# A change to a kernel

A Trainium2 kernel in Tile for eight cores. Each change is traced through the code before it is run; then its result is given, and at the end why.

## The inputs

From the reference program:

~~~python
kernel_name = 'mk_seq_preln_d1_jaxref_r8_8e1583'
~~~

The reference program's inputs, by name, type and shape, before any split over the cores:

~~~text
L0_attn_x: bfloat16 [16, 256, 128]
L0_attn_Wq: bfloat16 [128, 128]
L0_attn_bq: bfloat16 [128]
L0_attn_Wk: bfloat16 [128, 128]
L0_attn_bk: bfloat16 [128]
L0_attn_Wv: bfloat16 [128, 128]
L0_attn_bv: bfloat16 [128]
L0_attn_Wo: bfloat16 [128, 128]
L0_attn_bo: bfloat16 [128]
L0_ffn_Wg: bfloat16 [128, 8]
L0_ffn_Ws1: bfloat16 [128, 256]
L0_ffn_Ws3: bfloat16 [128, 256]
L0_ffn_Ws2: bfloat16 [256, 128]
L0_ffn_We1: bfloat16 [8, 128, 256]
L0_ffn_We3: bfloat16 [8, 128, 256]
L0_ffn_We2: bfloat16 [8, 256, 128]
~~~

## The kernel

This version passes the check below.

~~~python
import numpy as np
from concourse import mybir
BF = mybir.dt.bfloat16
HF = mybir.dt.float16
F32 = mybir.dt.float32
ACT = mybir.ActivationFunctionType
OP = mybir.AluOpType
ET = mybir.EngineType
H, DH, S, D, FF, E = 16, 8, 256, 128, 256, 8
SCALE = 1.0 / float(np.sqrt(DH))
def input_shard_spec():
    return {"L0_attn_x": (("core_a", "core_b", "hbm"), None, None)}
def _constants():
    p = np.arange(128)
    t = np.arange(2)
    pos = (2 * p[None, :] + t[:, None]).reshape(-1).astype(np.float32)
    inv = (1.0 / 10000.0 ** (np.arange(0, DH, 2, dtype=np.float32) / DH)).astype(np.float32)
    pair = (p % 8) // 2
    freq = np.where(pair % 2 == 0, inv[0], inv[2]).astype(np.float32)
    ang = freq[:, None] * pos[None, :]
    sign = np.where(p % 2 == 0, -1.0, 1.0).astype(np.float32)
    mask = np.zeros((128, 4), np.float32)
    mask[p, (p % 32) // 8] = 1.0
    return np.concatenate([np.eye(128, dtype=np.float32), mask, np.cos(ang), np.sin(ang) * sign[:, None]],
                          axis=1).astype(np.float16)
def kernel(tc, ins, outs):
    nc = tc.nc
    V, A, G, T, SP = nc.vector, nc.scalar, nc.gpsimd, nc.tensor, nc.sync
    x = ins["L0_attn_x"]
    out = outs[0]
    cb_d = nc.inline_tensor(_constants(), name="cb_tab")
    with tc.sbuf_pool(name="const", bufs=1) as cp, tc.sbuf_pool(name="work", bufs=2) as wp, \
            tc.psum_pool(name="pM", bufs=2) as pM, tc.psum_pool(name="pA", bufs=1) as pA:
        order_ = tc.manual_schedule(engines={ET.PE, ET.Activation, ET.DVE, ET.Pool, ET.SP})
        order_.__enter__()
        xs = cp.tile([128, 2, 2, 128], BF, name="xs")
        cb = cp.tile([128, 132], HF, name="cb")
        rope = cp.tile([128, 2, 256], HF, name="rope")
        W = {n: cp.tile([128, 128], BF, name="W" + n) for n in "qkvo"}
        brow = cp.tile([128, 4, 128], BF, name="brow")
        Wg = cp.tile([128, 8], BF, name="Wg")
        W1 = cp.tile([128, 9, 256], BF, name="W1")
        W3 = cp.tile([128, 9, 256], BF, name="W3")
        W2 = cp.tile([128, 9, 2, 128], BF, name="W2")
        def ldx(s):
            SP.dma_start(out=xs[:, s], in_=x[s, :, :].rearrange("(p t) d -> p t d", t=2))
        def ldw(n):
            SP.dma_start(out=W[n][:], in_=ins["L0_attn_W" + n][:, :])
        ldx(0)
        SP.dma_start(out=cb[:], in_=cb_d[:, 0:132])
        ldw("k")
        ldw("q")
        SP.dma_start(out=rope[:].rearrange("p a b -> p (a b)"), in_=cb_d[:, 132:644])
        ldw("v")
        ldx(1)
        ident = cb[:, 0:128]
        warm = cp.tile([128, 128], BF, name="warm")
        tiny = cp.tile([128, 4], F32, name="tiny")
        eps = cp.tile([128, 1], F32, name="eps")
        ones = cp.tile([128, 256], HF, name="ones")
        mhalf = cp.tile([128, 2], F32, name="mhalf")
        va = cp.tile([128, 2, 2, 16, 9], HF, name="va")
        mask = cp.tile([128, 4, 256], HF, name="mask")
        Wsw = {n: cp.tile([128, 128], BF, name="Wsw" + n) for n in "kq"}
        bsw = cp.tile([128, 2, 128], BF, name="bsw")
        G.memset(brow[:, 0:2], 0.0)
        V.memset(brow[:, 2:4], 0.0)
        for i, n in enumerate("kq"):
            G.dma_start(out=brow[0:1, i], in_=ins["L0_attn_b" + n][:].unsqueeze(0))
        SP.dma_start(out=brow[0:1, 2], in_=ins["L0_attn_bv"][:].unsqueeze(0))
        ldw("o")
        SP.dma_start(out=brow[0:1, 3], in_=ins["L0_attn_bo"][:].unsqueeze(0))
        SP.dma_start(out=Wg[:], in_=ins["L0_ffn_Wg"][:, :])
        SP.dma_start(out=W1[:, 8], in_=ins["L0_ffn_Ws1"][:, :])
        SP.dma_start(out=W3[:, 8], in_=ins["L0_ffn_Ws3"][:, :])
        SP.dma_start(out=W2[:, 8], in_=ins["L0_ffn_Ws2"][:, :].rearrange("(p c) d -> p c d", c=2))
        for h in range(2):
            es = slice(4 * h, 4 * h + 4)
            SP.dma_start(out=W1[:, es], in_=ins["L0_ffn_We1"][es].rearrange("e d f -> d e f"))
            SP.dma_start(out=W3[:, es], in_=ins["L0_ffn_We3"][es].rearrange("e d f -> d e f"))
            SP.dma_start(out=W2[:, es], in_=ins["L0_ffn_We2"][es].rearrange("e (p c) d -> p e c d", c=2))
        V.memset(warm[:], 0.0)
        V.memset(tiny[:], 1.0)
        V.memset(eps[:], 1e-5)
        V.memset(bsw[:], 0.0)
        V.memset(ones[:], 1.0)
        V.memset(mhalf[:], -0.5)
        V.memset(va[:, :, :, :, 8], 1.0)
        A.activation(tiny[:, 2:3], tiny[:, 0:1], ACT.Sqrt)
        def swap_w(n, eng):
            d2 = Wsw[n][:].rearrange("p (a b) -> p a b", b=2)
            s2 = W[n][:].rearrange("p (a b) -> p a b", b=2)
            for b in range(2):
                eng.tensor_copy(d2[:, :, b], s2[:, :, 1 - b])
        bd = bsw[0:1].rearrange("p i (a b) -> p i a b", b=2)
        bs = brow[0:1, 0:2].rearrange("p i (a b) -> p i a b", b=2)
        for b in range(2):
            G.tensor_copy(bd[:, :, :, b], bs[:, :, :, 1 - b])
        swap_w("k", G)
        G.tensor_copy(mask[:], cb[:, 128:132].unsqueeze(2).to_broadcast([128, 4, 256]))
        def pm(name="pm"):
            return pM.tile([128, 512], F32, name="pm")
        warm4 = warm[:].unsqueeze(1).to_broadcast([128, 4, 128])
        gt = [cp.tile([128, 2, 16], F32, name="gt%d" % s) for s in range(2)]
        rp = [cp.tile([128, 2, 8], F32, name="rp%d" % s) for s in range(2)]
        def warmup(n):
            wps = pm()
            for _ in range(n):
                T.matmul(wps[:], warm[:], warm4, start=True, stop=True)
        warmup(6)
        acc = [pA.tile([128, 512], F32, name="acc%d" % s) for s in range(2)]
        xn = [cp.tile([128, 2, 128], HF, name="xn%d" % s) for s in range(2)]
        xnT = [cp.tile([128, 256], HF, name="xnT%d" % s) for s in range(2)]
        rot = {n: [cp.tile([128, 256], HF, name="rot%s%d" % (n, s)) for s in range(2)] for n in "kq"}
        qz = [cp.tile([128, 16, 256], HF, name="qz%d" % s) for s in range(2)]
        V.memset(qz[0][:, 0:4], 0.0)
        mv1 = [cp.tile([128, 2, 2], F32, name="mv1%d" % s) for s in range(2)]
        rs1 = [cp.tile([128, 2], F32, name="rs1%d" % s) for s in range(2)]
        def stats1(s):
            mv, rs = mv1[s], rs1[s]
            st = wp.tile([128, 2, 6], F32, name="st1")
            for t in range(2):
                V.bn_stats(st[:, t], xs[:, s, t])
            for t in range(2):
                V.bn_aggr(mv[:, t], st[:, t])
            if s == 0:
                sd = wp.tile([128, 2], F32, name="sd")
                A.activation(sd[:], mv[:, :, 1], ACT.Sqrt, bias=eps[:])
                A.activation(tiny[:, 3:4], tiny[:, 0:1], ACT.Exp)
                V.reciprocal(rs[:], sd[:])
            else:
                ve = wp.tile([128, 2], F32, name="ve")
                V.tensor_scalar(ve[:], mv[:, :, 1], 1e-5, None, OP.add)
                G.tensor_tensor(rs[:], ve[:], mhalf[:], OP.pow)
        def norm1(s):
            for t in range(2):
                V.tensor_scalar(xn[s][:, t], xs[:, s, t], mv1[s][:, t, 0:1], rs1[s][:, t:t + 1], OP.subtract, OP.mult)
        def trans(src, dst, eng=None):
            p = pm()
            pb = p[:].bitcast(HF)
            for t in range(2):
                T.transpose(pb[:, t * 128:(t + 1) * 128], src(t), ident)
            if eng is A:
                A.copy(dst[:], pb[:, 0:256])
            else:
                V.tensor_copy(dst[:], pb[:, 0:256])
        def xT(s):
            trans(lambda t: xn[s][:, t], xnT[s])
        pp = {}
        def proj_b(n):
            i = "kq".index(n)
            p = pp[n, 0] = acc[1 - i]
            T.matmul(p[:, 0:256], brow[:, i], ones[:], start=True, stop=False, skip_group_check=True)
        def proj_s(n):
            T.matmul(pp[n, 0][:, 256:512], bsw[:, "kq".index(n)], ones[:], start=False, stop=False,
                     skip_group_check=True)
        def proj_w(n, s):
            if s:
                pp[n, s] = pm()
            p = pp[n, s]
            T.matmul(p[:, 0:256], W[n][:], xnT[s][:], start=bool(s), stop=True, skip_group_check=True)
            T.matmul(p[:, 256:512], Wsw[n][:], xnT[s][:], start=False, stop=True, skip_group_check=True)
        bcol = cp.tile([128, 4], F32, name="bcol")
        bvc = cp.tile([128, 1], BF, name="bvc")
        bo2 = cp.tile([128, 128], HF, name="bo2")
        G.memset(bo2[:], 0.0)
        def bias_cols():
            p = pm()
            rows = [brow[:, 0], bsw[:, 0], brow[:, 1], bsw[:, 1], brow[:, 2]]
            for j, r in enumerate(rows):
                T.matmul(p[:, j:j + 1], r, ones[:, 0:1], start=(j == 0), stop=True, skip_group_check=True)
            V.tensor_copy(bcol[:], p[:, 0:4])
            V.tensor_copy(bvc[:], p[:, 4:5])
        def bias_out():
            p = pm()
            T.matmul(p[0:1, 0:128], bvc[:], W["o"][:], start=True, stop=False, skip_group_check=True)
            T.matmul(p[0:1, 0:128], ones[:, 0:1], brow[:, 3], start=False, stop=True, skip_group_check=True)
            V.tensor_copy(bo2[0:1], p[0:1, 0:128])
        rr = {}
        kc = cp.tile([128, 512], HF, name="kc")
        def ropem(n, s, a, b):
            if (n, s) not in rr:
                rr[n, s] = wp.tile([128, 2, 256], HF, name="r")
            r = rr[n, s]
            if s:
                for h in range(2):
                    V.scalar_tensor_tensor(r[:, h, a:b], pp[n, s][:, 256 * h + a:256 * h + b],
                                           bcol[:, 2 * "kq".index(n) + h:2 * "kq".index(n) + h + 1],
                                           rope[:, h, a:b], OP.add, OP.mult)
                return
            pv_ = (kc if n == "k" else pp[n, s])[:].rearrange("p (h c) -> p h c", h=2)
            V.tensor_tensor(r[:, :, a:b], pv_[:, :, a:b], rope[:, :, a:b], OP.mult)
        def ropea(n, s, a, b):
            r = rr[n, s]
            V.tensor_tensor(rot[n][s][:, a:b], r[:, 0, a:b], r[:, 1, a:b], OP.add)
        def qgroup(s, g, a=0, n=4, eng=None):
            r = slice(32 * g, 32 * g + 32)
            (eng or V).tensor_tensor(qz[s][r, 4 * g + a:4 * g + a + n],
                                     rot["q"][s][r].unsqueeze(1).to_broadcast([32, n, 256]), mask[r, a:a + n], OP.mult)
        def vproj(s, eng=None):
            p = pm()
            for t in range(2):
                o = p[:, t * 128:(t + 1) * 128]
                T.matmul(o, xnT[s][:, t * 128:(t + 1) * 128], W["v"][:], start=(t == 0), stop=True,
                         skip_group_check=True)
            (A.copy if eng is A else V.tensor_copy)(
                va[:, s, :, :, 0:8], p[:, 0:256].rearrange("p (t h e) -> p t h e", t=2, h=16))
        oT = [cp.tile([128, 256], HF, name="oT%d" % s) for s in range(2)]
        xn2T = [cp.tile([128, 256], HF, name="xn2T%d" % s) for s in range(2)]
        xw = [cp.tile([128, 9, 256], BF, name="xw%d" % s) for s in range(2)]
        o_ = [cp.tile([128, 2, 16, 8], HF, name="o%d" % s) for s in range(2)]
        xn2 = [cp.tile([128, 2, 128], HF, name="xn2%d" % s) for s in range(2)]
        w = [cp.tile([128, 2, 8], HF, name="w%d" % s) for s in range(2)]
        wT = [cp.tile([16, 128], HF, name="wT%d" % s) for s in range(2)]
        wd = [nc.dram_tensor("wd%d" % s, [16, 128], HF) for s in range(2)]
        wB = [cp.tile([128, 2, 8, 128], HF, name="wB%d" % s) for s in range(2)]
        outsb = cp.tile([128, 2, 2, 128], BF, name="outsb")
        every = [cp.tile([128, 8, n], BF, name="every%d" % i) for i, n in enumerate((256, 128, 128))]
        pv = [acc[s][:, 0:288].rearrange("p (t h e) -> p t h e", t=2, h=16) for s in range(2)]
        st2 = {}
        def resid(p, s, t, first, stop):
            T.matmul(p, ident, xs[:, s, t], start=first, stop=False, skip_group_check=True)
            T.matmul(p, ones[:, 0:128], bo2[:], start=False, stop=False, skip_group_check=True)
            T.matmul(p, oT[s][:, t * 128:(t + 1) * 128], W["o"][:], start=False, stop=stop, skip_group_check=True)
        def m_rec(s):
            rc = wp.tile([128, 2, 16], F32, name="rc")
            V.reciprocal(rc[:], pv[s][:, :, :, 8])
            st2["rc", s] = rc
        def m_norm(s):
            rc = st2["rc", s]
            V.tensor_tensor(o_[s][:], pv[s][:, :, :, 0:8], rc[:].unsqueeze(3).to_broadcast([128, 2, 16, 8]),
                            OP.mult)
        def m_oT(s, eng=None):
            trans(lambda t: o_[s][:, t].rearrange("p h e -> p (h e)"), oT[s], eng)
        y_ = {}
        def m_wo(s):
            if s == 0:
                y_["all"] = pA.tile([128, 2, 2, 128], F32, name="acc0")
            y_[s] = y_["all"][:, s]
            for t in range(2):
                resid(y_[s][:, t], s, t, s + t == 0, True)
        def m_stats(s):
            p = y_[s].rearrange("p t d -> p (t d)")
            mv = wp.tile([128, 2, 2], F32, name="mv2")
            st = wp.tile([128, 2, 6], F32, name="st2")
            for t in range(2):
                V.bn_stats(st[:, t], p[:, t * 128:(t + 1) * 128])
            for t in range(2):
                V.bn_aggr(mv[:, t], st[:, t])
            ve = wp.tile([128, 2], F32, name="ve")
            V.tensor_scalar(ve[:], mv[:, :, 1], 1e-5, None, OP.add)
            rs = wp.tile([128, 2], F32, name="rs2")
            G.tensor_tensor(rs[:], ve[:], mhalf[:], OP.pow)
            st2["mv", s] = (mv, rs)
        def m_xn2(s):
            p = y_[s].rearrange("p t d -> p (t d)")
            mv, rs = st2["mv", s]
            if s == 1:
                nm = wp.tile([128, 2], F32, name="nm")
                V.scalar_tensor_tensor(nm[:], mv[:, :, 0], -1.0, rs[:], OP.mult, OP.mult)
                for t in range(2):
                    A.activation(xn2[s][:, t], p[:, t * 128:(t + 1) * 128], ACT.Identity, bias=nm[:, t:t + 1],
                                 scale=rs[:, t:t + 1])
                return
            for t in range(2):
                V.tensor_scalar(xn2[s][:, t], p[:, t * 128:(t + 1) * 128], mv[:, t, 0:1], rs[:, t:t + 1],
                                OP.subtract, OP.mult)
        def m_x2T(s, eng=None):
            trans(lambda t: xn2[s][:, t], xn2T[s], eng)
            V.tensor_scalar(xw[s][:, 8], xn2T[s][:], 1.0 / 3.0, None, OP.mult)
        def m_gate(s):
            pg = pm()
            for t in range(2):
                T.matmul(pg[:, t * 8:(t + 1) * 8], xn2T[s][:, t * 128:(t + 1) * 128], Wg[:],
                         start=(t == 0), stop=True, skip_group_check=True)
            st2["g", s] = pg
        def m_top2(s):
            m_top2a(s)
            m_top2b(s)
            m_top2c(s)
        def m_top2a(s):
            pg = st2["g", s]
            g8 = gt[s][:, :, 0:8]
            if s == 0:
                eg = wp.tile([128, 16], F32, name="eg")
                A.activation(eg[:], pg[:, 0:16], ACT.Exp, scale=-1.0)
                e1 = wp.tile([128, 16], F32, name="e1")
                V.tensor_scalar(e1[:], eg[:], 1.0, None, OP.add)
                V.reciprocal(g8, e1[:].rearrange("p (t e) -> p t e", t=2))
            else:
                z0 = wp.tile([128, 16], F32, name="z0")
                V.tensor_scalar(z0[:], pg[:, 0:16], 1e-20, None, OP.is_lt)
                z = wp.tile([128, 16], F32, name="eg")
                V.scalar_tensor_tensor(z[:], pg[:, 0:16], -1e-20, z0[:], OP.is_gt, OP.mult)
                x1 = wp.tile([128, 16], F32, name="e1")
                V.scalar_tensor_tensor(x1[:], z[:], 2e-20, pg[:, 0:16], OP.mult, OP.add)
                sg = wp.tile([128, 16], F32, name="sg")
                A.activation(sg[:], x1[:], ACT.Silu)
                st2["x", s] = (sg, x1)
        def m_top2b(s):
            g8 = gt[s][:, :, 0:8]
            if s == 1:
                sg, x1 = st2["x", s]
                rx = wp.tile([128, 16], F32, name="rx")
                V.reciprocal(rx[:], x1[:])
                V.tensor_tensor(g8, sg[:].rearrange("p (t e) -> p t e", t=2),
                                rx[:].rearrange("p (t e) -> p t e", t=2), OP.mult)
            m8 = wp.tile([128, 2, 8], F32, name="m8")
            for t in range(2):
                V.max(m8[:, t], gt[s][:, t, 0:8])
            st2["m", s] = m8
        def m_top2c(s):
            g8 = gt[s][:, :, 0:8]
            m8 = st2["m", s]
            V.tensor_copy(rp[s][:, :, 0:2], m8[:, :, 0:2])
            den = wp.tile([128, 2], F32, name="den")
            V.tensor_tensor(den[:], m8[:, :, 0], m8[:, :, 1], OP.add)
            rep = wp.tile([128, 2, 16], F32, name="rep")
            for t in range(2):
                V.match_replace(rep[:, t], rp[s][:, t], gt[s][:, t], 0.0)
            df = wp.tile([128, 2, 8], F32, name="df")
            V.tensor_tensor(df[:], g8, rep[:, :, 0:8], OP.subtract)
            rd = wp.tile([128, 2], F32, name="rd")
            V.reciprocal(rd[:], den[:])
            V.scalar_tensor_tensor(w[s][:], df[:], 1.0 / 3.0, rd[:].unsqueeze(2).to_broadcast([128, 2, 8]),
                                   OP.mult, OP.mult)
        def m_wT(s):
            p = pm()
            pb = p[:].bitcast(HF)
            T.transpose(pb[0:16, 0:128], w[s][:].rearrange("p t e -> p (t e)"), ident)
            V.tensor_copy(wT[s][:], pb[0:16, 0:128])
            SP.dma_start(out=wd[s][:, :], in_=wT[s][:])
            SP.dma_start(out=wB[s][:].rearrange("p t e n -> p (t e n)"),
                         in_=wd[s][:, :].flatten().unsqueeze(0).to_broadcast([128, 2048]))
        def x_pool(s, e0, e1, eng):
            for t in range(2):
                eng.tensor_tensor(xw[s][:, e0:e1, t * 128:(t + 1) * 128], wB[s][:, t, e0:e1],
                                  xn2T[s][:, t * 128:(t + 1) * 128].unsqueeze(1).to_broadcast([128, e1 - e0, 128]),
                                  OP.mult)
        def m_xw(s, ep):
            pw = (pM if ep == 0 else pA).tile([128, 2, 256], F32, name="pm" if ep == 0 else "acc1")
            for ei in range(2):
                for t in range(2):
                    e = 2 * ep + ei
                    T.matmul(pw[:, ei, t * 128:(t + 1) * 128], w[s][:, t, e:e + 1].to_broadcast([128, 128]),
                             ident, start=True, stop=True, skip_group_check=True)
            V.tensor_tensor(xw[s][:, 2 * ep:2 * ep + 2], pw[:],
                            xn2T[s][:].unsqueeze(1).to_broadcast([128, 2, 256]), OP.mult)
        def m_xq(s, t, e0):
            pw = (pM if e0 == 0 else pA).tile([128, 4, 128], F32, name="pm" if e0 == 0 else "acc1")
            for ei in range(4):
                T.matmul(pw[:, ei], w[s][:, t, e0 + ei:e0 + ei + 1].to_broadcast([128, 128]), ident,
                         start=True, stop=True, skip_group_check=True)
            n = slice(t * 128, (t + 1) * 128)
            V.tensor_tensor(xw[s][:, e0:e0 + 4, n], pw[:], xn2T[s][:, n].unsqueeze(1).to_broadcast([128, 4, 128]),
                            OP.mult)
        stats1(0)
        norm1(0)
        proj_b("k")
        proj_b("q")
        warmup(1)
        xT(0)
        swap_w("q", V)
        G.memset(qz[0][:, 4:8], 0.0)
        stats1(1)
        for g in range(2, 4):
            G.memset(qz[0][:, 4 * g:4 * g + 4], 0.0)
        for g in range(4):
            G.memset(qz[1][:, 4 * g:4 * g + 4], 0.0)
        for s in range(2):
            for i in range(8):
                G.memset(gt[s][:, :, 8 + i:9 + i], -1.0 - i)
                if i < 6:
                    G.memset(rp[s][:, :, 2 + i:3 + i], -1.0 - i)
        proj_s("k")
        proj_s("q")
        warmup(1)
        proj_w("k", 0)
        proj_w("q", 0)
        A.copy(kc[:], pp["k", 0][:])
        ropem("q", 0, 0, 256)
        ropem("k", 0, 0, 128)
        ropea("q", 0, 0, 256)
        ropea("k", 0, 0, 128)
        qgroup(0, 0, 0, 2)
        qgroup(0, 0, 2, 2)
        ropem("k", 0, 128, 256)
        ropea("k", 0, 128, 256)
        qgroup(0, 1)
        norm1(1)
        qgroup(0, 2)
        vproj(0, A)
        warmup(5)
        units = [(s, kt, list(range(4 * g, 4 * g + 4))) for s in range(2) for g in range(4) for kt in range(2)]
        with tc.psum_pool(name="pS", bufs=2) as pS:
            ps_ = {}
            pe_ = {}
            def score(i):
                s, kt, hs = units[i]
                ps = pS.tile([128, 4, 256], F32, name="ps")
                ks = slice(kt * 128, (kt + 1) * 128)
                for a in range(2):
                    h = hs[2 * a]
                    T.matmul(ps[:, 2 * a:2 * a + 2], rot["k"][s][:, ks], qz[s][:, h:h + 2], start=True, stop=True)
                ps_[i] = ps
            def expo(i):
                pe = wp.tile([128, 4, 256], BF, name="pe", bufs=3)
                for a in (0, 2) if i == 0 else (0,):
                    b = a + 2 if i == 0 else 4
                    A.activation(pe[:, a:b], ps_[i][:, a:b], ACT.Exp, scale=SCALE)
                pe_[i] = pe
            def pvmm(i):
                s, kt, hs = units[i]
                for a, h in enumerate(hs):
                    for qt in range(2):
                        T.matmul(pv[s][:, qt, h], pe_[i][:, a, qt * 128:(qt + 1) * 128],
                                 va[:, s, kt, h], start=(i % 8 == 0 and a + qt == 0),
                                 stop=(kt == 1), skip_group_check=True)
            pre = {}
            extra = {
                0: [lambda: xT(1), bias_cols, lambda: qgroup(0, 3)],
                1: [lambda: proj_w("k", 1), lambda: ropem("k", 1, 0, 256), lambda: ropea("k", 1, 0, 256)],
                2: [lambda: proj_w("q", 1), lambda: ropem("q", 1, 0, 256), lambda: ropea("q", 1, 0, 256)],
                3: [lambda: vproj(1), lambda: qgroup(1, 0), lambda: qgroup(1, 2, eng=G)],
                4: [bias_out, lambda: qgroup(1, 1)],
                8: [lambda: m_rec(0), lambda: m_norm(0)],
                9: [lambda: m_oT(0), lambda: qgroup(1, 3)],
                10: [lambda: m_wo(0), lambda: m_stats(0)],
                11: [lambda: m_xn2(0)],
                13: [lambda: m_x2T(0)],
                14: [lambda: m_gate(0), lambda: warmup(2)],
                15: [lambda: m_top2(0)],
            }
            score(0)
            score(1)
            for i in range(16):
                expo(i)
                for f in pre.get(i, ()):
                    f()
                if i + 2 < 16:
                    score(i + 2)
                if i > 0:
                    pvmm(i - 1)
                for f in extra.get(i, ()):
                    f()
            pvmm(15)
        A.activation(tiny[:, 2:3], tiny[:, 0:1], ACT.Silu)
        order_.__exit__(None, None, None)
        order_ = tc.manual_schedule(engines={ET.Pool, ET.SP})
        order_.__enter__()
        order = [(0, 0, 256, (e,)) for e in (8, 0, 1, 2, 3, 4, 5, 6, 7)]
        order += [(1, 0, 256, (8,))]
        for t in range(2):
            order += [(1, t * 128, 128, es) for es in ((0, 1), (2, 3), (4, 5), (6, 7))]
        NU = len(order)
        h1_, h3_, h_ = {}, {}, {}
        with tc.psum_pool(name="pH", bufs=2) as pH:
            def fill(i, Wt, src, name):
                s, n0, nt, es = order[i]
                p = pH.tile([128, 512], F32, name=name)
                v = p[:, 0:len(es) * 2 * nt].rearrange("p (e c n) -> p e c n", e=len(es), c=2)
                for ei, e in enumerate(es):
                    for c in range(2):
                        T.matmul(v[:, ei, c], Wt[:, e].rearrange("p (m c) -> p c m", c=2)[:, c],
                                 src(s, e)[:, n0:n0 + nt], start=True, stop=True, skip_group_check=True)
                return p
            def fill1(i):
                h1_[i] = fill(i, W1, lambda s, e: xn2T[s], "h1")
            def fill3(i):
                h3_[i] = fill(i, W3, lambda s, e: xw[s][:, e], "h3")
            def act(i):
                s, n0, nt, es = order[i]
                n = len(es) * 2 * nt
                sl = wp.tile([128, 512], BF, name="sl", bufs=3)
                A.activation(sl[:, 0:n], h1_[i][:, 0:n], ACT.Silu)
                h = wp.tile([128, 512], BF, name="h", bufs=3)
                src = h3_[i]
                if i in (3, 5, 7, 10, 12):
                    src = wp.tile([128, 512], BF, name="h3c")
                    A.copy(src[:, 0:n], h3_[i][:, 0:n])
                V.tensor_tensor(h[:, 0:n], src[:, 0:n], sl[:, 0:n], OP.mult)
                h_[i] = h[:, 0:n].rearrange("p (e c n) -> p e c n", e=len(es), c=2)
            def ymm(i):
                s, n0, nt, es = order[i]
                for t in range(nt // 128):
                    tt = n0 // 128 + t
                    for ei, e in enumerate(es):
                        for c in range(2):
                            T.matmul(y_[s][:, tt], h_[i][:, ei, c, t * 128:(t + 1) * 128], W2[:, e, c],
                                     start=False, stop=(e == 7 and c == 1), skip_group_check=True)
            def send(k):
                s, t0, nt = ((0, 0, 2), (1, 0, 1), (1, 1, 1))[k]
                A.copy(outsb[:, s, t0:t0 + nt], y_[s][:, t0:t0 + nt])
                with tc.collective(replica_groups=[list(range(8))], shared_outs=[every[k][:]], sems=1) as cc:
                    (recv,) = cc.sems
                    inc = cc.remote_dma_broadcast_einops(
                        every[k][:], outsb[:, s, t0:t0 + nt].rearrange("p t d -> p (t d)"), remote_sem=recv,
                        repeat="R p f -> S p R f")
                    cc.wait_inc(recv, inc, acquire=[every[k][:]])
                o = out[:, :, :].rearrange("(r s) (p t) d -> s p r t d", s=2, t=2)[s]
                SP.dma_start(out=o[:, :, t0:t0 + nt], in_=every[k][:].rearrange("p r (t d) -> p r t d", t=nt))
            hb = {
                0: [lambda: m_xw(0, 1)],
                1: [lambda: m_xw(0, 2)],
                6: [lambda: m_xq(1, 0, 0)],
                8: [lambda: m_xq(1, 0, 4)],
                9: [lambda: send(0)],
                10: [lambda: m_xq(1, 1, 0)],
                12: [lambda: m_xq(1, 1, 4)],
                14: [lambda: send(1)],
            }
            m_rec(1)
            m_norm(1)
            m_oT(1, A)
            m_xw(0, 0)
            m_wo(1)
            m_stats(1)
            m_wT(0)
            m_xn2(1)
            m_x2T(1, A)
            m_gate(1)
            m_top2(1)
            x_pool(0, 6, 8, G)
            fill1(0)
            fill3(0)
            fill1(1)
            fill3(1)
            for i in range(NU):
                act(i)
                if i > 0:
                    ymm(i - 1)
                if i + 2 < NU:
                    fill1(i + 2)
                for f in hb.get(i, ()):
                    f()
                if i + 2 < NU:
                    fill3(i + 2)
            ymm(NU - 1)
            send(2)
        order_.__exit__(None, None, None)
~~~

## The check

Each version is built for the chip and then run in the instruction-level simulator with its race detector on. The run must end, and the outputs must be finite and agree with the reference within bounds. A version can fail by a data race, a semaphore race, a deadlock, NaN or inf, wrong values, a read of memory that it has not written, or a refusal by the build. The simulator fills memory that was never written with NaN and refuses most reads of bytes that still belong to an earlier tile. Tile gives a tile its slot at its first write; tiles of one tag take their slots in the order in which the code first writes them, while other ready work may be reordered; a deadlock over slots is found when the kernel is built. The race detector takes semaphore waits and drains, with what follows from them, as order. Queue order serves between TensorE's matmuls and transposes, except in the row-tile case below; on another engine it does not order a compute instruction's write after an earlier compute instruction's read, whatever the distance. It also counts as data races, when nothing orders them, two engines on one PSUM bank and 32-partition quadrant, reads included; two matmuls from different row tiles of one tiling mode into one bank and quadrant; and two Pool instructions in which different Q7 cores both read or both write the same 16 partitions, the cores being counted from each operand's start partition. A wait on an engine's compute instruction covers its earlier compute instructions. Most reads of SBUF or PSUM bytes last written under another tensor's name are refused, padding included.

## Change 1, to the kernel above

~~~diff
--- before.py
+++ after.py
@@ -6,6 +6,7 @@
 ACT = mybir.ActivationFunctionType
 OP = mybir.AluOpType
 ET = mybir.EngineType
+AX = mybir.AxisListType
 H, DH, S, D, FF, E = 16, 8, 256, 128, 256, 8
 SCALE = 1.0 / float(np.sqrt(DH))
 def input_shard_spec():
@@ -222,24 +223,38 @@
             T.matmul(p, ident, xs[:, s, t], start=first, stop=False, skip_group_check=True)
             T.matmul(p, ones[:, 0:128], bo2[:], start=False, stop=False, skip_group_check=True)
             T.matmul(p, oT[s][:, t * 128:(t + 1) * 128], W["o"][:], start=False, stop=stop, skip_group_check=True)
-        def m_rec(s):
-            rc = wp.tile([128, 2, 16], F32, name="rc")
-            V.reciprocal(rc[:], pv[s][:, :, :, 8])
-            st2["rc", s] = rc
-        def m_norm(s):
-            rc = st2["rc", s]
-            V.tensor_tensor(o_[s][:], pv[s][:, :, :, 0:8], rc[:].unsqueeze(3).to_broadcast([128, 2, 16, 8]),
+        rcs = [cp.tile([128, 2, 16], F32, name="rc%d" % s) for s in range(2)]
+        okc = cp.tile([128, 2, 32], HF, name="okc")
+        flag = cp.tile([1, 1], mybir.dt.int32, name="flag")
+        def m_rec(s, src=None):
+            V.reciprocal(rcs[s][:], (pv[s] if src is None else src)[:, :, :, 8])
+        def m_check(s):
+            rc = rcs[s][:].rearrange("p t h -> p (t h)")
+            lo = wp.tile([128, 32], F32, name="lo")
+            G.tensor_scalar(lo[:], rc, 1e18, None, OP.is_le)
+            hi = wp.tile([128, 32], F32, name="hi")
+            G.tensor_scalar(hi[:], rc, 1e-30, None, OP.is_ge)
+            G.tensor_tensor(okc[:, s], lo[:], hi[:], OP.mult)
+        def m_flag():
+            p = pm()
+            T.matmul(p[0:1, 0:64], ones[:, 0:1], okc[:].rearrange("p s c -> p (s c)"), start=True, stop=True)
+            mn = wp.tile([1, 1], F32, name="mn")
+            V.tensor_reduce(mn[:], p[0:1, 0:64], AX.X, OP.min)
+            V.tensor_scalar(flag[:], mn[:], 127.5, None, OP.is_lt)
+        def m_norm(s, src=None):
+            rc = rcs[s]
+            V.tensor_tensor(o_[s][:], (pv[s] if src is None else src)[:, :, :, 0:8], rc[:].unsqueeze(3).to_broadcast([128, 2, 16, 8]),
                             OP.mult)
         def m_oT(s, eng=None):
             trans(lambda t: o_[s][:, t].rearrange("p h e -> p (h e)"), oT[s], eng)
         y_ = {}
         def m_wo(s):
-            if s == 0:
+            if s == 0 and "all" not in y_:
                 y_["all"] = pA.tile([128, 2, 2, 128], F32, name="acc0")
             y_[s] = y_["all"][:, s]
             for t in range(2):
                 resid(y_[s][:, t], s, t, s + t == 0, True)
-        def m_stats(s):
+        def m_stats(s, pool=True):
             p = y_[s].rearrange("p t d -> p (t d)")
             mv = wp.tile([128, 2, 2], F32, name="mv2")
             st = wp.tile([128, 2, 6], F32, name="st2")
@@ -250,7 +265,12 @@
             ve = wp.tile([128, 2], F32, name="ve")
             V.tensor_scalar(ve[:], mv[:, :, 1], 1e-5, None, OP.add)
             rs = wp.tile([128, 2], F32, name="rs2")
-            G.tensor_tensor(rs[:], ve[:], mhalf[:], OP.pow)
+            if pool:
+                G.tensor_tensor(rs[:], ve[:], mhalf[:], OP.pow)
+            else:
+                sd = wp.tile([128, 2], F32, name="sd2")
+                A.activation(sd[:], ve[:], ACT.Sqrt)
+                V.reciprocal(rs[:], sd[:])
             st2["mv", s] = (mv, rs)
         def m_xn2(s):
             p = y_[s].rearrange("p t d -> p (t d)")
@@ -425,7 +445,7 @@
                 4: [bias_out, lambda: qgroup(1, 1)],
                 8: [lambda: m_rec(0), lambda: m_norm(0)],
                 9: [lambda: m_oT(0), lambda: qgroup(1, 3)],
-                10: [lambda: m_wo(0), lambda: m_stats(0)],
+                10: [lambda: m_wo(0), lambda: m_stats(0), lambda: m_check(0)],
                 11: [lambda: m_xn2(0)],
                 13: [lambda: m_x2T(0)],
                 14: [lambda: m_gate(0), lambda: warmup(2)],
@@ -453,29 +473,33 @@
         for t in range(2):
             order += [(1, t * 128, 128, es) for es in ((0, 1), (2, 3), (4, 5), (6, 7))]
         NU = len(order)
-        h1_, h3_, h_ = {}, {}, {}
+        h1_, h3_, h_, hs_ = {}, {}, {}, {}
         with tc.psum_pool(name="pH", bufs=2) as pH:
-            def fill(i, Wt, src, name):
+            def fill(i, Wt, src, p):
                 s, n0, nt, es = order[i]
-                p = pH.tile([128, 512], F32, name=name)
                 v = p[:, 0:len(es) * 2 * nt].rearrange("p (e c n) -> p e c n", e=len(es), c=2)
                 for ei, e in enumerate(es):
                     for c in range(2):
                         T.matmul(v[:, ei, c], Wt[:, e].rearrange("p (m c) -> p c m", c=2)[:, c],
                                  src(s, e)[:, n0:n0 + nt], start=True, stop=True, skip_group_check=True)
-                return p
             def fill1(i):
-                h1_[i] = fill(i, W1, lambda s, e: xn2T[s], "h1")
+                if i not in h1_:
+                    h1_[i] = pH.tile([128, 512], F32, name="h1")
+                fill(i, W1, lambda s, e: xn2T[s], h1_[i])
             def fill3(i):
-                h3_[i] = fill(i, W3, lambda s, e: xw[s][:, e], "h3")
-            def act(i):
+                if i not in h3_:
+                    h3_[i] = pH.tile([128, 512], F32, name="h3")
+                fill(i, W3, lambda s, e: xw[s][:, e], h3_[i])
+            def act(i, copy=True):
                 s, n0, nt, es = order[i]
                 n = len(es) * 2 * nt
                 sl = wp.tile([128, 512], BF, name="sl", bufs=3)
                 A.activation(sl[:, 0:n], h1_[i][:, 0:n], ACT.Silu)
-                h = wp.tile([128, 512], BF, name="h", bufs=3)
+                if i not in hs_:
+                    hs_[i] = wp.tile([128, 512], BF, name="h", bufs=3)
+                h = hs_[i]
                 src = h3_[i]
-                if i in (3, 5, 7, 10, 12):
+                if copy and i in (3, 5, 7, 10, 12):
                     src = wp.tile([128, 512], BF, name="h3c")
                     A.copy(src[:, 0:n], h3_[i][:, 0:n])
                 V.tensor_tensor(h[:, 0:n], src[:, 0:n], sl[:, 0:n], OP.mult)
@@ -520,12 +544,70 @@
             m_x2T(1, A)
             m_gate(1)
             m_top2(1)
+            m_check(1)
             x_pool(0, 6, 8, G)
             fill1(0)
             fill3(0)
             fill1(1)
             fill3(1)
+            def safe_attention():
+                for s in range(2):
+                    acc_ = pm()
+                    pvx = acc_[:, 0:288].rearrange("p (t h e) -> p t h e", t=2, h=16)
+                    for h in range(16):
+                        for qt in range(2):
+                            p = pm()
+                            T.matmul(p[:, 0:256], qz[s][:, h, qt * 128:(qt + 1) * 128], rot["k"][s][:],
+                                     start=True, stop=True, skip_group_check=True)
+                            mx = wp.tile([128, 1], F32, name="mx")
+                            V.tensor_reduce(mx[:], p[:, 0:256], AX.X, OP.max)
+                            nx = wp.tile([128, 1], F32, name="nx")
+                            V.tensor_scalar(nx[:], mx[:], -SCALE, None, OP.mult)
+                            pr = wp.tile([128, 256], HF, name="pr")
+                            A.activation(pr[:], p[:, 0:256], ACT.Exp, scale=SCALE, bias=nx[:])
+                            pb = p[:, 256:512].bitcast(HF)
+                            for kt in range(2):
+                                T.transpose(pb[:, kt * 128:(kt + 1) * 128], pr[:, kt * 128:(kt + 1) * 128], ident)
+                            pt = wp.tile([128, 256], HF, name="pt")
+                            V.tensor_copy(pt[:], pb[:, 0:256])
+                            for kt in range(2):
+                                T.matmul(pvx[:, qt, h], pt[:, kt * 128:(kt + 1) * 128], va[:, s, kt, h],
+                                         start=(h + qt + kt == 0), stop=(kt == 1), skip_group_check=True)
+                    m_rec(s, pvx)
+                    m_norm(s, pvx)
+                    m_oT(s)
+            def redo(n):
+                safe_attention()
+                for s in range(2):
+                    m_wo(s)
+                for s in range(2):
+                    m_stats(s, pool=False)
+                    m_xn2(s)
+                    m_x2T(s)
+                    m_gate(s)
+                    m_top2(s)
+                    for ep in range(4):
+                        m_xw(s, ep)
+                for i in range(n):
+                    hs = h1_[i], h3_[i], hs_[i]
+                    h1_[i], h3_[i] = pm(), pm()
+                    if i < n - 1:
+                        hs_[i] = wp.tile([128, 512], BF, name="hx")
+                    fill1(i)
+                    fill3(i)
+                    act(i, copy=False)
+                    if i < n - 1:
+                        ymm(i)
+                    h1_[i], h3_[i], hs_[i] = hs
+                for i in (n, n + 1):
+                    fill1(i)
+                    fill3(i)
+            m_flag()
             for i in range(NU):
+                if i == 9:
+                    rv = nc.values_load(flag[:], engines=(ET.PE, ET.Activation, ET.DVE), min_val=0, max_val=1)
+                    with tc.If(rv > 0):
+                        redo(9)
                 act(i)
                 if i > 0:
                     ymm(i - 1)
~~~

### Trace

**Step 1. Hunks in order.**
- `AX` is added as an alias for the axis list.
- `rc` leaves the `wp` pool. `rcs[0..1]` (128 B each), `okc` ([128,2,32] fp16) and `flag` ([1,1] int32) join `cp`. `m_check` is new on Pool, with tags `lo` and `hi`. `m_flag` uses one `pm` bank and tag `mn`. `m_rec` and `m_norm` take an optional source.
- `m_wo` keeps one `acc0` tile for y. `m_stats(pool=False)` uses Sqrt and reciprocal, tag `sd2`.
- Unit 10 gains `m_check(0)`.
- `fill` is handed its PSUM tile. `h1_`, `h3_` and `hs_` are reused if they already exist. `act` may skip its copy.
- `m_check(1)`, `safe_attention`, `redo`, `m_flag` and an `If` at i == 9 are added.

**Step 2. Who writes `okc` and `flag`?** `m_check(0)` writes `okc[:, 0]` and `m_check(1)` writes `okc[:, 1]`, each [128,32]. `m_flag` reads all 64 columns, after both in code order. `rcs[0]` comes from `V.reciprocal` at unit 8 and is read at unit 10. `rcs[1]` comes from `m_rec(1)`, before `m_check(1)`. All bytes have a writer under their own names. Pool's operands are `rcs`, `lo`, `hi` and `okc`, all SBUF, so the rule that GpSimd cannot touch PSUM is kept.

Are there Pool core races? Every operand of `m_check` starts at partition 0, so core k stays on its own 16 partitions among these three instructions. The tile dependencies order `lo` and `hi` before the product.

**Step 3. Value of the flag.** `T.matmul(p[0:1, 0:64], ones[:, 0:1], okc...)` has K=128, M=1, N=64, both operands fp16. It counts passing partitions per column. With all passing, each column is 128, exact in fp32. The min is 128, `128 < 127.5` is 0, and 0 converts to int32 0.

Does the data pass? `rc` is one over a sum of 256 exponentials of normalised projections. The limits 1e-30 and 1e18 correspond to sums of 1e30 and 1e-18. Scores that exceed these would need magnitudes of many tens, which the passing kernel, exponentiating without a maximum, gives no sign of. If a column did fail, the branch must itself be right, so it is traced too.

**Step 4. The manual order in the first part.** Pool's sequence around unit 10 is the pow of `m_stats(0)`, then three `m_check(0)` instructions. V waits for the pow in `m_xn2(0)` at unit 11. `m_check(0)` needs only `rcs[0]`, from unit 8. In the second part Pool runs the pow of `m_stats(1)`, then `m_check(1)`, then `x_pool`. `m_check(1)` needs `m_rec(1)` only. No cycle arises.

**Step 5. `pm` slots outside the branch.** `m_flag` follows `m_gate(1)` in tag order. `m_xq(1,0,0)` at i = 6 is next. Its predecessors are read by instructions that do not wait on later `pm` tiles. The bank total is pM 2, pA 2, pH 2×2, which is 8, unchanged.

**Step 6. `pm` slots in `safe_attention`.** `acc_ = pm()` is called first, but the first write is to `p` of (h=0, qt=0): slot A. `acc_` is first written at the first `pvx` matmul: slot B. The second `p` needs A, which frees after `V.tensor_copy(pt[:], ...)`, which awaits nothing later. This repeats through h=8 and to h=15, qt=1. `m_rec` and `m_norm` read `pvx`, then `m_oT` takes one slot. For s=1 the pattern repeats. There is no slot deadlock.

**Step 7. Contents there.** The scores matmul has stationary [128,128] and moving [128,256], giving queries on partitions. Both transposes go to `p[:, 256:512]` after Exp has read columns 0 to 255, and tile dependencies order the same bank. Does their bit clearing hurt? `pvx` is in another bank. `start=(h + qt + kt == 0)` clears that bank once; each later 9-column block overwrites and then adds on kt=1. `qz`, `rot` and `va` are not rewritten after attention, so the sources still hold.

**Step 8. `redo` tail.** `m_wo(0)` finds `"all" in y_` and starts with `s + t == 0`, clearing the y bank; the other three regions then overwrite. Only units 0 to 7 have been added to y at i = 9, since `ymm(8)` follows `act(9)`. The loop redoes `ymm` for 0 to 7 and, at i = 8, writes the original `hs_[8]`, which the outer `ymm(8)` reads. Units 0 to 8 are all s=0, so y_[1] loses nothing.

The loop's two `pm` tiles per trip fit two slots: trip 0 uses both, trip 4 reuses them after Silu and the product, and trip 8 does likewise. `hx` has two buffers. `m_xw` with ep=0 uses `pm`, while ep 1 to 3 use `acc1`, whose previous holder `m_xq(1,0,4)` was consumed at i = 8. Units 9 and 10 were filled at i = 7 and 8, and `for i in (n, n + 1)` refills the same tiles. `act(9)` and `act(10)` then read refreshed data; `m_xq(1,1,*)` later reads the refreshed `w`.

**Step 9. Engines in the branch.** `values_load` names PE, Activation and DVE. Does any redo instruction run elsewhere? `pool=False` avoids G; `m_wT`, `x_pool` and `send` are absent; `m_top2` uses V and A. None does. Collectives stay outside, so cores that branch differently would still send equally.

Could waits hoisted into the branch be lost when it is skipped? How the builder joins its clocks after an `If` is not in the printed lines, so no fault can be rested on it. The Trainium skill does say a missing activation set gives silent wrong results, but also that loads are placed per block, before every activation needing one.

**Step 10. Operand rules.** `tensor_reduce` reads PSUM and writes [1,1] or [128,1] in SBUF. No V instruction has two PSUM tensors: `m_norm` pairs `pvx` with `rcs`; `act` pairs h3 with `sl`. fp16 is written to PSUM only by transposes. SBUF growth is a few KiB against a table of well under half the partition.

**Step 11. Forecast.** No certain fault was found. The riskiest new access is the conditional rewrite of live tiles (`h1_[9]`, `h3_[10]`, `hs_[8]`, y) inside `with tc.If(rv > 0):`. The flag of 0 skips it, and the tile dependencies order it if taken. The residual risk is the builder's handling of the branch. A pass is expected.

Verdict before the run: it passes the check (chance of passing: 70 in 100).

### Result

The version passed the check.

## Why change 1 passed

A near version deadlocked:

~~~text
concourse.bass_interp.DeadlockException: Deadlock detected!
Tile h1_874 (needed by I-875, InstMatmult from kernel.py::483) is waiting for a slot of tag 'h1' (without tag= or offset=, a tile's tag is its name) of pool 'pH' (bufs=2); all of that tag's slots are held by h1_838, h1_860.
Tile h3_885 (needed by I-886, InstMatmult from kernel.py::483) is waiting for a slot of tag 'h3' (without tag= or offset=, a tile's tag is its name) of pool 'pH' (bufs=2); all of that tag's slots are held by h3_847, h3_863.
If the tiles on a line above must be live at the same time, raise bufs= for their tag or give some of them another tag.
[cut]
~~~

From that version to this one:

~~~diff
--- before.py
+++ after.py
@@ -591,6 +591,6 @@
                 for i in range(n):
                     hs = h1_[i], h3_[i], hs_[i]
+                    h1_[i], h3_[i] = pm(), pm()
                     if i < n - 1:
-                        h1_[i], h3_[i] = pm(), pm()
                         hs_[i] = wp.tile([128, 512], BF, name="hx")
                     fill1(i)
~~~

The fragile place is trip i = 8 of `redo(9)`. `pH` has two slots each for `h1` and `h3`. Before the `If`, the outer loop at i = 8 has already run `fill1(10)` and `fill3(10)`, and units 8 and 10 take turns on one slot. `h1_[i], h3_[i] = pm(), pm()` stands outside `if i < n - 1:`, so trip 8 also recomputes in `pm` tiles. The original `h1_[8]` and `h3_[8]` then have `act(8)` as their last reader, ahead of `redo`, and unit 10 can take their slots. `h1_[9]`, `h1_[10]` and their `h3` partners, refilled in the branch, are the two live holders there. `hs_[8]` can stay the original tile, because tag `h` has three slots and `act(9)` comes after the branch.

In the near version that line was under the `if`. Trip 8 therefore wrote and read the original unit-8 tiles inside the branch, which kept their slots held until it, while unit 10's first writes came before it. The message fits: `h1_874` waits on `h1_838` and `h1_860`, and `h3_885` on two `h3` tiles; the gaps between the numbers, counted against `fill1`, `hb` and `fill3` at i = 6, 7 and 8, fit unit 10 behind units 8 and 9. The deciding rule, that a slot stays held until its tile's last access, comes from the code read with the message.

On a chip. No chip run of this version is shown, and a pass in the simulator leaves that open.

The trace in hindsight. The forecast was right. Step 8 decided it: it saw that "trip 8 does likewise" use `pm`, and that units 9 and 10 were filled at i = 7 and 8. It stopped short of the main risk, because it never said that unit 10 already needs unit 8's `h1` and `h3` slots before the branch. Step 3's belief that the data stays inside the limits, and step 9's remark on the builder's join, rest on unprinted lines. The pass settles that the build accepts the branch and its slots. It does not show that the branch ran, so the values in `redo` remain not run as far as the result shows.

To carry over. When a conditional block recomputes pipeline stages, list every tile it touches again and check that no later tile of the same tag is first written before the block while needing that tile's slot.
